# A change to a kernel

A Trainium2 kernel in Tile. Each change is traced through the code before it is run; then its result is given, and at the end why.

## The inputs

From the reference program:

~~~python
kernel_name = 'mk_pixart_seq_d1_seqx_r4_5fe24f'
~~~

The reference program's inputs, by name, type and shape:

~~~text
x: float32 [16, 256, 256]
cond_1024: float32 [16, 256]
ctx_1024: float32 [16, 256, 256]
L0_xcond_W_mod: float32 [256, 1536]
L0_xcond_b_mod: float32 [1536]
L0_xcond_W_qkv: float32 [256, 768]
L0_xcond_b_qkv: float32 [768]
L0_xcond_W_proj: float32 [256, 256]
L0_xcond_b_proj: float32 [256]
L0_xcond_W_qc: float32 [256, 256]
L0_xcond_b_qc: float32 [256]
L0_xcond_W_kvc: float32 [256, 512]
L0_xcond_b_kvc: float32 [512]
L0_xcond_W_cproj: float32 [256, 256]
L0_xcond_b_cproj: float32 [256]
L0_xcond_W_mlp1: float32 [256, 1024]
L0_xcond_b_mlp1: float32 [1024]
L0_xcond_W_mlp2: float32 [1024, 256]
L0_xcond_b_mlp2: float32 [256]
~~~

## The kernel

This version passes the check below. Parts that the changes do not touch are left out, as marked.

~~~python
from collections import defaultdict
from itertools import islice, zip_longest
from contextlib import ExitStack
import concourse.bass as bass
import concourse.tile as tile
from concourse import mybir
from concourse.masks import make_identity
from concourse._compat import with_exitstack
F32 = mybir.dt.float32
F32R = mybir.dt.float32r
AF = mybir.ActivationFunctionType
ALU = mybir.AluOpType
AX = mybir.AxisListType
P = 128
EPS = 1e-6
@with_exitstack
def pixart_block(
    ctx: ExitStack,
    tc: tile.TileContext,
    x, cond, ctxt,
    W_mod, b_mod, W_qkv, W_proj, b_proj, W_qc, W_kvc,
    W_cproj, b_cproj, W_mlp1, W_mlp2, b_mlp2, bias_rows,
    out,
):
    nc = tc.nc
    B, N, H = x.shape
    NH = 16
    HD = H // NH
    SCALE = HD ** -0.5
    NT = N // P
    KC = H // P
    MLP = W_mlp1.shape[1]
    NF = MLP // P
    class InOrder:
        def __init__(self, eng, on):
            self.eng, self.on = eng, on
        def __getattr__(self, op):
            f = getattr(self.eng, op)
            def issue(*a, **k):
                i = f(*a, **k)
                return tc.keep_in_program_order(i) if self.on else i
            return issue
    E_ = {'M': ((-46, -37, -26, -24, -20, -20, -18), (-24, -17, -10, -8, 1, 1, 1), (-3, 1, 4, 7, 9, 9, 9), (8, 11, 13, 15)), 'LN': {'s': 'pool', 'c': 'pool', 'q': 'pool'}, 'ON': (1, 1, 1), 'H': (7, 11, 14, 15), 'AP': 23, 'DV': (1, 2), 'E': (-14, -6, -2, 2), 'HP': (1, 0, 2), 'W1P': [(-9, 2), (-8, 2), (-7, 2), (-6, 2), (-4, 5), (-4, 7), (-3, 1), (-3, 5)], 'W2P': [(-4, 4), (-4, 7), (-3, 2), (-3, 4), (-3, 6), (-3, 7), (-2, 0), (-2, 2), (-2, 4), (-2, 6), (-1, 0)], 'PRE': 'z0qp z0kp load ld2 ld3 rest L0a L0b silu b9 brow turn b2 L0f scale hik lok T0t shift b1 T0h T0l hiq one0a loq hiv bk K0a K0m L1a L1n lov L2a L2b bq K0h K0x K0y L1e K0l K0s Q0a Q0m Q0h Q0x0 Q0y0a T1t Q0l Q0s0 Q0r ldm T1h V0a V0b z1qa T1l bv L2c z1kp L3a L3b L3p L3c K1a K1b', 'SL': {(-1, 0): 'Q1a Q1b K1x K1y K1l K1s', (-1, 1): 'T2t T2h T2p V1a Q1x Q1y Q1l Q1s', (-1, 2): 'V1b rest', (-1, 3): 'rest z2ka', (-1, 4): 'M0 rest one1 ld4', (-1, 5): 'K2a vone', (-1, 6): 'K2m z2qa', (-1, 7): 'cpm2 c1 one2', (0, 0): 'cpm0 rest', (0, 1): 'rest', (0, 4): 'rest', (1, 0): 'rest', (1, 2): 'rest', (1, 4): 'rest'}}
    PE = InOrder(nc.tensor, True)
    ACT, DVE, POOL, SP = (InOrder(e, True) for e in (nc.scalar, nc.vector, nc.gpsimd, nc.sync))
    const = ctx.enter_context(tc.tile_pool(name="const", bufs=1))
    work = ctx.enter_context(tc.tile_pool(name="work", bufs=2))
    dram = ctx.enter_context(tc.tile_pool(name="dram", bufs=2, space=bass.MemoryType.DRAM))
    psum = ctx.enter_context(tc.tile_pool(name="psum", bufs=2, space=bass.MemoryType.PSUM))
    LONG, SHORT = "gen", "tr"
    def ps_gen(name, tag=SHORT):
        return psum.tile([P, 512], F32, tag=tag, name=name, bufs=1 if tag == LONG else 3)
    zw = work.tile([P, 2, 256], F32, tag="R", name="zw", bufs=1)[:, 0]
    DVE.memset(zw, 0.0)
    wz = const.tile([P, P], F32, name="wz")
    DVE.memset(wz, 0.0)
    ident = const.tile([P, P], F32, name="ident")
    make_identity(nc, ident)
    mxs = const.tile([P, 4, 80], F32, name="mxs")
    POOL.memset(mxs, 0.0)
    mxs = [mxs[:, i] for i in range(4)]
    mhalf = const.tile([P, 2], F32, name="mhalf")
    POOL.memset(mhalf, -0.5)
    def gap(pool, n, name):
        pool.tile([P, n // 4], F32, tag=name, name=name, bufs=1)
    APART = 16
    big, qks = [], []
    for i in range(3):
        if i == 2:
            gap(const, 64, "gap_w2")
        t = const.tile([P, 16 * N + APART], F32R, name=f"big{i}")
        big.append(t[:, :16 * N].rearrange("p (s a n) -> p s a n", s=2, n=N))
        qks.append([t[:, c:c + 8 * N].rearrange("p (a n) -> p a n", n=N) for c in (0, 8 * N + APART)])
    vts = [const.tile([P, NT, NH, 32], F32, name=f"v{i}") for i in range(3)]
    wt = const.tile([P, 16 * H + 2 * APART], F32R, name="wself")
    wself = wt[:, :16 * H].rearrange("p (a h) -> p a h", h=H)
    wtok = wt[:, 8 * H + 2 * APART:].rearrange("p (a h) -> p a h", h=H)
    cb = const.tile([P, H], F32, name="cb")
    ones = cb[:8]
    DVE.memset(ones, 1.0)
    sw = work.tile([P, 2, 256], F32, tag="y", name="sw", bufs=1)
# ... lines 82 to 85 left out
    ct_ = work.tile([B, 2, H], F32, tag="qkh", name="c_sb", bufs=3)
# ... lines 87 to 89 left out
    X = {}
    def tok(ap, b):
        return ap[b].rearrange("(t p) h -> p t h", p=P)
    def load_x(b):
        X[b] = work.tile([P, NT, H], F32, tag="x", name=f"x_{b}", bufs=6)
        SP.dma_start(X[b], tok(x, b))
    brow = const.tile([32, P], F32, name="brow")
    def stage(w_ap, c0, name, tag="pt", bufs=5, t=None, q=SP):
        if t is None:
            t = work.tile([P, KC, H], F32, tag=tag, name=name, bufs=bufs)
        q.dma_start(t, w_ap[:, c0:c0 + H].rearrange("(k p) c -> p k c", p=P))
        return t
    def apart(w):
        return w.rearrange("p k (q c) -> p k c q", c=KC)
    def chunks_of(w):
        return w.rearrange("p k (c q) -> p k c q", c=KC)
    def split(hi, lo, src, eng=POOL, hp=0):
        (DVE, POOL, ACT)[E_['HP'][hp]].tensor_copy(hi, src) if E_['HP'][hp] < 2 else ACT.copy(hi, src)
        eng.tensor_tensor(lo, src, hi, ALU.subtract)
    def stage_rows(t, w_ap):
        for i in range(4):
            r = i % 2 * P + i // 2 * 64
            SP.dma_start(t[32 * i:32 * i + 32], w_ap[r:r + 64].rearrange("(g q) c -> q g c", q=32))
    def wtile(name, c):
        return [const.tile([P, KC, c], F32R, name=f"{name}{s}") for s in ("h", "l")]
# ... lines 115 to 118 left out
    cpT = const.tile([P, 12, B], F32, name="cpT")
    bqkv = const.tile([P, 6, B], F32, name="bqkv")
    sc1 = const.tile([P, 2, 2, B], F32, name="sc1")
    bT = const.tile([P, 32], F32, name="bT")
    bP = const.tile([P, 2, 2, KC], F32, name="bP")
    sT = const.tile([P, KC, B], F32, name="sT")
    gd = dram.tile([B, 4, H], F32, name="gd", bufs=1)
    cd = dram.tile([1, H], F32, name="cd", bufs=1)
    st = psum.tile([P, 2, 512], F32, tag="st", name="st", bufs=1)
    sp = psum.tile([P, 2, 512], F32, tag="s", name="s", bufs=1)
    spots = []
    def cols(dst, src, rhs, bias, name, stack=False, more=0.0):
        pst = st[:, len(spots) % 2, 2 * B * len(spots):]
        spots.append(name)
        n = 0
        for w in src:
            for t in range(w.shape[2] // P):
                for k in range(KC):
                    PE.matmul(pst[:, n * B:n * B + P], w[:, k, t::2] if stack else w[:, k, t * P:(t + 1) * P], rhs[:, k],
                              start=(k == 0), stop=(k == KC - 1))
                n += 1
        DVE.scalar_tensor_tensor(dst, pst[:, :n * B].rearrange("p (n b) -> p n b", b=B), more,
                                 bias.unsqueeze(2).to_broadcast([P, n, B]), ALU.add, ALU.add)
    def busy(n, where):
        for _ in range(n):
            PE.matmul(where[:, :P], zw[:, :P], zw[:, :P], start=True, stop=True)
    ts = [work.tile([P, 2, KC, H], F32, tag="pt", name=f"wf{i}", bufs=5) for i in range(3)]
    wm0, wm1, wk, wq, wv = (ts[i // 2][:, i % 2] for i in range(5))
    dummy = const.tile([P, 2], F32, name="dummy")
    def f_load():
        X[0] = work.tile([P, NT, H], F32, tag="x", name="x_0", bufs=6)
        ACT.dma_start(X[0], tok(x, 0))
        for i, r in enumerate((BQKV, BQC)):
            ACT.dma_start(bP[:, i], bias_rows[r:r + 4].rearrange("(s r) (q c) -> (r q) s c", r=2, c=KC))
        stage(W_mod, H, "", t=wm1)
        SP.dma_start(brow, bias_rows)
        stage(W_qkv, H, "", t=wk)
        stage(W_mod, 0, "", t=wm0)
        stage(W_qkv, 0, "", t=wq)
        load_x(1)
        stage(W_qkv, 2 * H, "", t=wv)
    def f_silu():
        ACT.activation(dummy, mhalf, AF.Tanh)
        ACT.activation(th, c_sb, AF.Tanh, scale=0.5)
        DVE.scalar_tensor_tensor(th, th, 1.0, c_sb, ALU.add, ALU.mult)
    def f_turn():
        pst = st[:, 1, 480:]
        for k in range(KC):
            PE.transpose(pst[:, k * B:(k + 1) * B], th[:, k * P:(k + 1) * P], ident[:B, :B])
        for dst in (sw[:, :, :B], sT):
            ACT.mul(dst, pst[:, :KC * B].rearrange("p (k b) -> p k b", k=KC), 0.5)
    def f_brow():
        pst = sp[:, 1, :32]
        PE.transpose(pst[:, :32], brow, ident[:32, :32])
        ACT.copy(bT, pst[:, :32])
    def f_scale():
        cols(sc1[:, 0], [wm1], sw, bT[:, BMOD + 2:BMOD + 4], "scale", more=1.0)
    def f_shift():
        cols(shT[:, :, :B], [wm0], sw, bT[:, BMOD:BMOD + 2], "shift")
    def f_b(i):
        w = (wq, wk, wv)[i]
        cols(bqkv[:, 2 * i:2 * i + 2], [w], shT, bP[:, 0, i] if i < 2 else bT[:, BQKV + 4:BQKV + 6],
             "b" + "qkv"[i], i < 2)
    def f_hi(i):
        src, dst = (wq, wk, wv)[i], (Wq, Wk, Wv)[i][0]
        if i < 2:
            src, dst = apart(src), chunks_of(dst)
        ACT.copy(dst, src)
    def f_lo(i):
        w = (Wq, Wk, Wv)[i]
        if i < 2:
            POOL.tensor_tensor(chunks_of(w[1]), apart((wq, wk)[i]), chunks_of(w[0]), ALU.subtract)
        else:
            POOL.tensor_tensor(w[1], wv, w[0], ALU.subtract)
    def f_mod_load():
        for k, w in ((0, wm0), (2, wm1)):
            stage(W_mod, (3 + k // 2) * H, "", t=w)
    def f_mod(k):
        pst = ps_gen(f"cpm{k}", SHORT)
        for n in range(KC):
            for i in range(KC):
                PE.matmul(pst[:, n * B:(n + 1) * B], (wm0, wm1)[k // 2][:, i, n * P:(n + 1) * P], sT[:, i],
                          start=(i == 0), stop=(i == KC - 1))
        DVE.tensor_tensor(cpT[:, 6 + k:8 + k], pst[:, :KC * B].rearrange("p (n b) -> p n b", b=B),
                          bT[:, BMOD + 6 + k:BMOD + 8 + k].unsqueeze(2).to_broadcast([P, KC, B]), ALU.add)
        if k:
            DVE.tensor_scalar(sc1[:, 1], cpT[:, 8:10], 1.0, None, ALU.add)
    def setup_rest():
        gb = work.tile([B, 2, 2, H], F32, tag="pt", name="gb", bufs=5)
        gA, bb = gb[:, 0], gb[:, 1]
        cs = work.tile([1, 2, H], F32, tag="xg", name="cs")
# ... lines 210 to 219 left out
        ACT.copy(gA[:, 0], pst[:B, :H])
        POOL.tensor_tensor(gA[:, 0], gA[:, 0], bb[:, 0], ALU.add)
        yield
        pst = ps_gen("ps_pb")
        for k in range(KC):
            PE.matmul(pst[:B, :H], bqkv[:, 4 + k], wp[:, k], start=(k == 0), stop=(k == KC - 1))
        ACT.copy(gA[:, 1], pst[:B, :H])
        POOL.tensor_tensor(gA[:, 1], gA[:, 1], bb[:, 1], ALU.add)
        POOL.tensor_tensor(gA[:, 1], gA[:, 1], gA[:, 0], ALU.mult)
        SP.dma_start(gd[:, 0:2], gA)
# ... lines 230 to 235 left out
        ACT.copy(cs, pst[:1, :H])
        POOL.tensor_tensor(bc, cs, bc, ALU.add)
        SP.dma_start(cd, bc)
        yield
# ... lines 240 to 254 left out
    def layernorm(src, name):
        o = Box()
        def stats():
            o.st = work.tile([P, NT, 6], F32, tag="bnst", bufs=4, name=f"st_{name}")
            for t in range(NT):
                DVE.bn_stats(o.st[:, t], src()[:, t])
        def rstd(power=True):
            o.mv = work.tile([P, NT, 2], F32, tag="bnmv", bufs=4, name=f"mv_{name}")
            for t in range(NT):
                DVE.bn_aggr(o.mv[:, t], o.st[:, t])
            o.rs = work.tile([P, NT], F32, tag="rstd", bufs=4, name=f"rs_{name}")
            if power:
                o.pow()
        def pow():
            POOL.tensor_scalar(o.rs, o.mv[:, :, 1], EPS, None, ALU.add)
            POOL.tensor_tensor(o.rs, o.rs, mhalf, ALU.pow)
        def apply(eng=E_['LN'].get(name[0])):
            o.xn = work.tile([P, NT, H], F32, tag="xn", name=f"xn_{name}", bufs=3)
            for t in range(NT):
                if eng == "act":
                    ACT.activation(o.xn[:, t], src()[:, t], AF.Identity, bias=o.nb[:, t:t + 1],
                                   scale=o.rs[:, t:t + 1])
                else:
                    (DVE if eng == "dve" else POOL).tensor_scalar(
                        o.xn[:, t], src()[:, t], o.mv[:, t, 0:1], o.rs[:, t:t + 1],
                        ALU.subtract, ALU.mult)
        def apply_half(t, eng=POOL):
            if t == 0:
                o.xn = work.tile([P, NT, H], F32, tag="xn", name=f"xn_{name}", bufs=3)
                eng.tensor_scalar(o.xn[:, t], src()[:, t], o.mv[:, t, 0:1], o.rs[:, t:t + 1],
                                   ALU.subtract, ALU.mult)
            else:
                ACT.activation(o.xn[:, t], src()[:, t], AF.Identity, bias=o.nb[:, t:t + 1],
                               scale=o.rs[:, t:t + 1])
        def rstd_bias():
            rstd(False)
            o.nb = work.tile([P, NT], F32, tag="rstd", name=f"nb_{name}", bufs=4)
            DVE.tensor_scalar(o.nb, o.mv[:, :, 0], -1.0, None, ALU.mult)
            pow()
            POOL.tensor_tensor(o.nb, o.nb, o.rs, ALU.mult)
        o.rstd_bias = rstd_bias
        def apply_bias():
            o.nb = work.tile([P, NT], F32, tag="rstd", name=f"nb_{name}", bufs=4)
            DVE.scalar_tensor_tensor(o.nb, o.mv[:, :, 0], -1.0, o.rs, ALU.mult, ALU.mult)
        o.apply_half, o.apply_bias = apply_half, apply_bias
        def stat(t):
            if t == 0:
                o.st = work.tile([P, NT, 6], F32, tag="bnst", bufs=4, name=f"st_{name}")
            DVE.bn_stats(o.st[:, t], src()[:, t])
        o.steps, o.pow, o.stat = [stats, rstd, apply], pow, stat
        return o
    def transposed(src, name, scale=None, pool=False):
        o = Box()
        def place():
            o.ps = ps_gen(f"psT_{name}", SHORT)
        def turn(fs=range(KC)):
            if len(fs) == KC:
                place()
            for f in fs:
                for t in range(NT):
                    PE.transpose(o.ps[:, f * N + t * P:f * N + (t + 1) * P],
                                 src()[:, t, f * P:(f + 1) * P], ident)
        def half(h, behind=None):
            rows = slice(64 * h, 64 * h + 64)
            for f in range(KC):
                for t in range(NT):
                    c = f * N + t * P + 64 * h
                    i = PE.transpose(o.ps[:, c:c + 64], src()[rows, t, f * P:(f + 1) * P], ident[rows, rows])
                    if behind is not None:
                        tc.add_manual_dep(i.ins, behind.ins.name, mybir.DependencyInfo(
                            mybir.DependencyClass.Sync, mybir.DependencyReason.DATA), reason="lanes of one bank")
                        behind = None
                    yield i
        o.half = half
        def high():
            hi = work.tile([P, KC, N], F32R, tag="xTh", name=f"xTh_{name}", bufs=4)
            lo = work.tile([P, KC, N], F32R, tag="xTl", name=f"xTl_{name}", bufs=4)
            o.xT = (hi, lo)
            if scale is None:
                ACT.copy(hi.rearrange("p k n -> p (k n)"), o.ps)
            else:
                for f in range(KC):
                    ACT.activation(hi[:, f], o.ps[:, f * N:(f + 1) * N], AF.Identity, scale=scale[f])
        def low():
            hi, lo = o.xT
            if scale is None:
                DVE.tensor_tensor(lo.rearrange("p k n -> p (k n)"), o.ps,
                                  hi.rearrange("p k n -> p (k n)"), ALU.subtract)
            else:
                for f in range(KC):
                    DVE.scalar_tensor_tensor(lo[:, f], o.ps[:, f * N:(f + 1) * N], scale[f],
                                             hi[:, f], ALU.mult, ALU.subtract)
        def full():
            o.y = work.tile([P, KC, N], F32, tag="y", name=f"y_{name}", bufs=1)
            if scale is None:
                ACT.copy(o.y.rearrange("p k n -> p (k n)"), o.ps)
            else:
                for f in range(KC):
                    ACT.activation(o.y[:, f], o.ps[:, f * N:(f + 1) * N], AF.Identity, scale=scale[f])
        def rest_pool():
            hi, lo = o.xT
            POOL.tensor_tensor(lo, o.y, hi, ALU.subtract)
        def low_pool():
            full()
            rest_pool()
        o.full, o.rest_pool, o.place = full, rest_pool, place
        o.parts = [turn, high, low]
        o.low_pool = low_pool
        o.turn, o.high, o.low = turn, high, low_pool if pool else low
        return o
    def mm3(dst, W, f, xT):
        n = 0
        for k in range(KC):
            for a, b in ((W[0], xT[0]), (W[0], xT[1]), (W[1], xT[0])):
                PE.matmul(dst, a[:, k, f * P:(f + 1) * P], b[:, k],
                          start=(n == 0), stop=(n == 3 * KC - 1))
                n += 1
    def mm3_tok(dst, xT, t, W, kn=KC, start=True, stop=True):
        n = 0
        for k in range(kn):
            for a, b in ((xT[0], W[0]), (xT[0], W[1]), (xT[1], W[0])):
                PE.matmul(dst, a[:, k, t * P:(t + 1) * P], b[:, k],
                          start=(start and n == 0), stop=(stop and n == 3 * kn - 1))
                n += 1
    def lane(o, half):
        rows = slice(half * 64, half * 64 + 64)
        for low in (False, True):
            for f in range(2):
                for k in range(KC):
                    for a, b in (((1, 0),) if low else ((0, 0), (0, 1))):
                        xT, W = o.src.xT, o.W
                        x_, w_ = xT[a][rows, k], W[b][rows, k]
                        if o.tok:
                            x_ = x_[:, f * P:(f + 1) * P]
                        else:
                            w_ = w_[:, f * P:(f + 1) * P]
                        i = PE.matmul(o.ps[:, f * N:(f + 1) * N], *((x_, w_) if o.tok else (w_, x_)),
                                      start=o.fresh, stop=(half == 1 and low and k == KC - 1),
                                      skip_group_check=True)
                        if half and o.behind:
                            tc.add_manual_dep(i.ins, o.behind.ins.name, mybir.DependencyInfo(
                                mybir.DependencyClass.Sync, mybir.DependencyReason.DATA), reason="lanes of one bank")
                            o.behind = None
                        o.fresh = False
                        yield
    def begin_of(x):
        x.ps, x.fresh, x.behind = ps_gen(f"ps_{x.name}", LONG if x.tok else SHORT), True, None
    def side_by_side(x, y):
        return [lane(o, half) if o else iter(()) for half, o in enumerate((x, y))]
    def lanes(x, y):
        if x:
            begin_of(x)
        return zip_longest(*side_by_side(x, y))
    def uneven(pair, n0=12, n1=12):
        run(zip_longest(*(islice(p, n) for p, n in zip(pair, (n0, n1)))))
    def run(steps, n=12):
        for _ in islice(steps, n):
            pass
    def to_stack(W, src, bias, dst, which, name):
        o = Box()
        lo_row = (2, 1)[which]
        o.W, o.src, o.tok, o.name = W, src, False, name
        def first():
            o.ps = ps_gen(f"ps_{name}", SHORT)
            mm3(o.ps[:, 0:N], W, 0, src.xT)
        def third():
            mm3(o.ps[:, N:], W, 1, src.xT)
        def second():
            third()
            high()
        def high():
            o.hi = work.tile([P, KC, N], F32R, tag="qkh", name=f"h_{name}", bufs=3)
            for f in range(KC):
                i = ACT.activation(o.hi[:, f], o.ps[:, f * N:(f + 1) * N], AF.Identity, bias=bias[f])
                if f == 0:
                    o.copied = i
        def low():
            if name == "k0":
                gap(work, 64, "gap_l")
            o.lo = work.tile([P, KC, N], F32R, tag="qkl", name=f"l_{name}", bufs=3)
            if name == "k0":
                gap(work, 192 + 128, "gap_mx")
            for f in range(KC):
                DVE.scalar_tensor_tensor(o.lo[:, f], o.ps[:, f * N:(f + 1) * N], bias[f], o.hi[:, f],
                                         ALU.add, ALU.subtract)
        def low_pool():
            o.lo = work.tile([P, KC, N], F32R, tag="qkl", name=f"l_{name}", bufs=3)
            y = work.tile([P, KC, N], F32, tag="y", name=f"y_{name}", bufs=1)
            for f in range(KC):
                ACT.activation(y[:, f], o.ps[:, f * N:(f + 1) * N], AF.Identity, bias=bias[f])
            POOL.tensor_tensor(o.lo, y, o.hi, ALU.subtract)
        def send(part, q=SP):
            row = (0, 3 - lo_row, lo_row)[part]
            q.dma_start(dst[row:row + 4 * 31 + 1:4].bitcast(F32), (o.hi if part < 2 else o.lo).bitcast(F32))
        def send_some(part, gs, q=SP):
            row, src = (0, 3 - lo_row, lo_row)[part], o.hi if part < 2 else o.lo
            for g in gs:
                q.dma_start(dst[row:row + 4 * 31 + 1:4, 2 * g:2 * g + 2].bitcast(F32),
                            src[g:g + 4 * 31 + 1:4].bitcast(F32))
        o.send, o.send_some = send, send_some
        o.parts = [first, second, low]
        o.third = third
        o.low_pool = low_pool
        o.high, o.low = high, low
        o.send_high = lambda: [send(part) for part in range(2)]
        o.send_low = lambda: send(2)
        o.steps = [first, second]
        return o
    def to_v(W, src, vt, name):
        o = Box()
        o.W, o.src, o.tok, o.name = W, src, True, f"v_{name}"
        def first():
            o.ps = ps_gen(f"psv_{name}", LONG)
            mm3_tok(o.ps[:, 0:H], src.xT, 0, W)
        def second():
            mm3_tok(o.ps[:, H:], src.xT, 1, W)
            keep()
        def keep():
            ACT.copy(vt[:, :, :, 0:2 * HD:2], o.ps.rearrange("p (t h i) -> p t h i", t=NT, h=NH))
        o.steps = [first, second]
        o.keep = keep
        return o
    X1 = {}
    G = {}
    X2d = dram.tile([B, N, H], F32, name="x2d", bufs=1)
    def load(u):
        if u.kind == "s":
            load_x(u.b)
        else:
            u.ct = work.tile([P, NT, H], F32, tag="c", name=f"c_{u.b}")
            SP.dma_start(u.ct, tok(ctxt, u.b))
    def bc_t(ap):
        return ap.unsqueeze(1).to_broadcast([P, NT, H])
    def build_pre(u):
        b = u.b
        if u.kind == "s":
            ln = layernorm(lambda: X[b], f"s{b}")
            u.ln = [ln]
            T = transposed(lambda: ln.xn, f"s{b}", [sc1[:, 0, f, b:b + 1] for f in range(KC)])
            u.T = [T]
            u.K = to_stack(Wk, T, [bqkv[:, 2 + f, b:b + 1] for f in range(KC)], u.k, 1, f"k{b}")
            u.Q = to_stack(Wq, T, [bqkv[:, f, b:b + 1] for f in range(KC)], u.q, 0, f"q{b}")
            u.V = to_v(Wv, T, u.v, f"s{b}")
        else:
            lc = layernorm(lambda: u.ct, f"c{b}")
            lx = layernorm(lambda: X1[b], f"q{b}")
            u.ln = [lc, lx]
            Tc = transposed(lambda: lc.xn, f"c{b}", pool=True)
            Tx = transposed(lambda: lx.xn, f"q{b}", pool=True)
            u.T = [Tc, Tx]
            u.K = to_stack(Wkc, Tc, [bP[:, 1, 1, f:f + 1] for f in range(KC)], u.k, 1, f"kc{b}")
            u.Q = to_stack(Wqc, Tx, [bP[:, 1, 0, f:f + 1] for f in range(KC)], u.q, 0, f"qc{b}")
            u.V = to_v(Wvc, Tc, u.v, f"c{b}")
    def build_post(u):
        b, name = u.b, f"{u.kind}{u.b}"
        W = Wp if u.kind == "s" else Wcp
        o = Box()
        def begin():
            if u.kind == "c":
                return
            G[b] = work.tile([P, 2, H], F32, tag="g", name=f"g_{b}", bufs=3)
            SP.dma_start(G[b].rearrange("p a h -> p (a h)"),
                         gd[b, 0:2].rearrange("a h -> (a h)").partition_broadcast(P))
        def gate():
            if u.kind == "c":
                return
            o.xg = work.tile([P, NT, H], F32, tag="xg", name=f"xg_{b}")
            POOL.tensor_tensor(o.xg, X[b], bc_t(G[b][:, 1]), ALU.add)
        def pull_sums(G):
            if G == 0:
                o.U = work.tile([P, KC, N], F32, tag="U", name=f"U_{name}")
                o.S = work.tile([P, 32], F32, tag="S", name=f"S_{name}")
            SP.dma_start(o.S[64 * G:64 * G + 64], u.oT[1:98:32, G])
        def pull_values(G):
            SP.dma_start(o.U[64 * G:64 * G + 64], u.oT[0:P - 1:2, G])
        def pull(G):
            pull_sums(G)
            pull_values(G)
        o.pull_sums, o.pull_values = pull_sums, pull_values
        def recip():
            DVE.reciprocal(o.S, o.S)
        def spread():
            o.rd = dram.tile([2, 4, 2 * N], F32, tag="rd", name=f"rd_{name}")
            SP.dma_start(o.rd, o.S)
        def back():
            o.R = work.tile([P, KC, N], F32, tag="R", name=f"R_{name}", bufs=1)
            SP.dma_start(o.R, o.rd.rearrange("g h n -> (g h) n").unsqueeze(1).to_broadcast([8, HD, 2 * N]))
        def norm(eng=POOL):
            eng.tensor_tensor(o.U, o.U, o.R, ALU.mult)
        aT = Box()
        def high(eng=POOL):
            aT.xT = [work.tile([P, KC, N], F32R, tag=f"xT{c}", name=f"xT{c}_a{name}", bufs=4) for c in "hl"]
            eng.tensor_copy(aT.xT[0], o.U)
        def low(eng=POOL):
            eng.tensor_tensor(aT.xT[1], o.U, aT.xT[0], ALU.subtract)
        def proj(t, tag=LONG):
            if t == 0:
                o.ps = ps_gen(f"psP_{name}", tag)
            mm3_tok(o.ps[:, t * H:(t + 1) * H], aT.xT, t, W)
        def end():
            t1 = work.tile([P, NT, H], F32, tag="t1", name=f"t1_{name}")
            o.t1 = t1
            ACT.copy(t1.rearrange("p t h -> p (t h)"), o.ps)
        def add():
            t1 = o.t1
            if u.kind == "s":
                POOL.tensor_tensor(t1, t1, bc_t(G[b][:, 0]), ALU.mult)
                X1[b] = work.tile([P, NT, H], F32, tag="x1", name=f"x1_{b}", bufs=6)
                POOL.tensor_tensor(X1[b], o.xg, t1, ALU.add)
            else:
                POOL.tensor_tensor(t1, t1, X1[b], ALU.add)
                o.out = t1
        def store():
            if u.kind == "c":
                SP.dma_start(tok(X2d, b), o.out)
        o.W, o.src, o.tok, o.name = W, aT, True, f"P_{name}"
        o.begin, o.gate, o.proj, o.end, o.add, o.store = begin, gate, proj, end, add, store
        o.pull, o.recip, o.spread, o.back, o.norm, o.high, o.low = pull, recip, spread, back, norm, high, low
        o.added = False
        u.post = o
    def heads(g):
        return [(par, 2 * g + j) for j in range(2) for par in range(2)]
# ... lines 577 to 598 left out
    def place_of_max(u, g):
        four = lambda w: w[:, :16].rearrange("p (r a t) -> p r a t", r=2, a=4)
        if u.n == 0 and g < 4:
            return four(mxs[2 + g // 2]), slice(2 * (g % 2), 2 * (g % 2) + 2)
        if g in (1, 2):
            return four(mxs[u.n % 2]), slice(2 * g - 2, 2 * g)
        w = mxs[2 + (u.n - (g == 0)) % 2][:, :16].rearrange("p (i r a t) -> p i r a t", i=2, r=2, a=2)
        return w[:, int(g == 0)], slice(0, 2)
    def m_part(u, hf):
        pst = ps_gen(f"psm_{u.n}_{hf}", SHORT)[:16, :P]
        PE.transpose(pst, mxs[2 + hf][:, :16], ident)
        m_row(pst, (u, 4 * hf, 4))
    def m_half(w, pst, h):
        rows = slice(64 * h, 64 * h + 64)
        PE.transpose(pst[:w.shape[1], rows], w[rows], ident[rows, rows])
    def m_row(pst, *parts):
        m = work.tile([16, P], F32R, tag="m", name="m", bufs=1)
        ACT.mul(m[:pst.shape[0]], pst, -1.0)
        row = 0
        for u, pair, n in parts:
            SP.dma_start(u.q[63:P:64, pair:pair + n, :].bitcast(F32), m[row:row + 4 * n].bitcast(F32))
            row += 4 * n
    def t_part(u, pair, par):
        for c in range(NT):
            PE.matmul(st[:, par, c * N:(c + 1) * N],
                      u.k[par * 64:par * 64 + 64, pair, c * P:(c + 1) * P],
                      u.q[par * 64:par * 64 + 64, pair, :], start=True, stop=True)
            if c == 0:
                yield
        yield
    def exp(u, pair):
        u.pt[pair] = work.tile([P, 2, NT, N], F32, tag="pt", name=f"pt_{u.n}_{pair}", bufs=5)
        ACT.activation(u.pt[pair].rearrange("p r c n -> p (r c n)"), st.rearrange("p r n -> p (r n)"),
                       AF.Exp, scale=SCALE)
    later = []
    def exps():
        for f in later:
            f()
        later.clear()
    def in_turn(*pieces):
        for _ in range(2):
            for f in pieces:
                next(f)
    def begin_o(u, g):
        if u.at_g != g:
            u.at_g = g
            u.po = ps_gen(f"o_{u.n}_{g}", SHORT).rearrange("p (g n) -> p g n", g=2)
    def av_part(u, g):
        if g % 2 == 0:
            begin_o(u, g)
        for c in range(NT):
            for h in range(4):
                par, pair = h // 2, 2 * g + h % 2
                PE.matmul(u.po[h * 32:(h + 1) * 32, g % 2], u.v[:, c, par * 8 + pair], u.pt[pair][:, par, c],
                          start=(c == 0), stop=(c == NT - 1), tile_position=(0, h * 32))
        if g == 3:
            o_out(u, 1)
    def o_out(u, half):
        if True:
            if half == 0:
                u.oT = work.tile([P, 2, 2, N], F32, tag="oT", name=f"oT_{u.n}", bufs=1)
            ACT.copy(u.oT[:, half].rearrange("p g n -> p (g n)"), u.po.rearrange("p g n -> p (g n)"))
    AHEAD = 5
# ... lines 662 to 666 left out
    units = []
    for n, (kind, b) in enumerate(seq):
        u = Box()
        u.n, u.kind, u.b = n, kind, b
        u.v = vts[n % 3]
        u.q, u.k = qks[n % 3]
        u.pt = {}
        u.ready, u.at_g = False, None
        units.append(u)
    nu = len(units)
    M = {}
    order = [0] + list(range(2, B)) + [1]
    def mlp_load(b):
        m = M[b] = Box()
        m.h, m.hT = {}, {}
        m.xt = work.tile([P, NT, H], F32, tag="x", name=f"x2_{b}", bufs=6)
        SP.dma_start(m.xt, tok(X2d, b))
        m.ln = layernorm(lambda: m.xt, f"m{b}")
    def mlp_bias(b):
        POOL.tensor_tensor(M[b].xt, M[b].xt, bc_t(cb), ALU.add)
    def mlp_stats(b):
        M[b].ln.steps[0]()
        M[b].ln.steps[1]()
    def mlp_apply(b):
        M[b].ln.steps[2]("pool" if b < 2 else "dve")
    def mlp_residual(b):
        m = M[b]
        m.g = work.tile([P, 2, H], F32, tag="g", name=f"gm_{b}", bufs=3)
        SP.dma_start(m.g.rearrange("p a h -> p (a h)"),
                     gd[b, 2:4].rearrange("a h -> (a h)").partition_broadcast(P))
        m.xg = work.tile([P, NT, H], F32, tag="xg", name=f"xmg_{b}")
        DVE.tensor_tensor(m.xg, m.xt, bc_t(m.g[:, 1]), ALU.add)
    def mlp_T(b):
        m = M[b]
        pst = m.ps = ps_gen(f"psT_m{b}", SHORT if b == 2 else LONG)
        for f in range(KC):
            for t in range(NT):
                PE.transpose(pst[:, f * N + t * P:f * N + (t + 1) * P],
                             m.ln.xn[:, t, f * P:(f + 1) * P], ident)
    def mlp_xT(b, f):
        m = M[b]
        if f == 0:
            m.y = work.tile([P, KC, N], F32, tag="y", name=f"xTf_m{b}", bufs=1)
            m.xT = [work.tile([P, KC, N], F32R, tag=f"xT{c}", name=f"xT{c}_m{b}", bufs=4) for c in "hl"]
        y, (hi, lo), src = m.y, m.xT, m.ps[:, f * N:(f + 1) * N]
        DVE.tensor_scalar(y[:, f], src, sc1[:, 1, f, b:b + 1], cpT[:, 6 + f, b:b + 1], ALU.mult, ALU.add)
        if b not in E_['DV']:
            ACT.activation(hi[:, f], src, AF.Identity, bias=cpT[:, 6 + f, b:b + 1], scale=sc1[:, 1, f, b:b + 1])
        elif f == KC - 1:
            DVE.tensor_copy(hi, y)
        if f == KC - 1:
            (DVE if b else POOL).tensor_tensor(lo, y, hi, ALU.subtract)
    def mlp_x0(b):
        mlp_xT(b, 0)
    def mlp_x1(b):
        mlp_xT(b, 1)
    NCH = NF // 2
    def in_values(i, t):
        return vts[i][:, t].rearrange("p h i -> p (h i)").rearrange("p (j n) -> p j n", j=2)
    def mlp_first(b, c, park=None):
# ... lines 727 to 729 left out
        if park is not None:
            if isinstance(park[0], str):
                kept = work.tile([P, 2, N], F32, tag=park[0], name=f"hk_{b}_{c}", bufs=park[1])
            else:
                kept = in_values(*park)
            for j in range(2):
                f = BM1 + 2 * c + j
                if b or c == NCH - 1:
                    DVE.tensor_scalar(kept[:, j], ph[:, j], bT[:, f:f + 1], None, ALU.add)
                else:
                    ACT.activation(kept[:, j], ph[:, j], AF.Identity, bias=bT[:, f:f + 1])
            ph = kept
        M[b].h[c] = ph
    def mlp_ahead(b, c):
        ph = M[b].h.pop(c)
        hf = work.tile([P, 2, N], F32, tag="pt", name=f"hf_{b}_{c}", bufs=5)
        hh, hl = (big[0][:, i, 2 * c:2 * c + 2] for i in range(2))
        ACT.activation(hf, ph, AF.Gelu_apprx_tanh)
        yield
        ACT.activation(hh, ph, AF.Gelu_apprx_tanh)
        POOL.tensor_tensor(hl, hf, hh, ALU.subtract)
        M[b].hT[c] = (hh, hl)
        yield
    def mlp_gelu(b, c):
# ... lines 754 to 756 left out
        hf = work.tile([P, 2, N], F32, tag="pt", name=f"hf_{b}_{c}", bufs=5)
        hh = work.tile([P, 2, N], F32R, tag="qkh", name=f"hh_{b}_{c}", bufs=3)
        hl = work.tile([P, 2, N], F32R, tag="qkl", name=f"hl_{b}_{c}", bufs=3)
        for dst in (hf, hh):
# ... lines 761 to 763 left out
            for j in range(2):
                f = BM1 + 2 * c + j
                ACT.activation(dst[:, j], ph[:, j], AF.Gelu_apprx_tanh, bias=bT[:, f:f + 1])
        POOL.tensor_tensor(hl, hf, hh, ALU.subtract)
        M[b].hT[c] = (hh, hl)
    def mlp_second(b, c):
# ... lines 770 to 778 left out
        elif c == NCH - 1:
            t1 = work.tile([P, NT, H], F32, tag="t1", name=f"mt_{b}")
            for t in range(NT):
                DVE.tensor_tensor(t1[:, t], m.po[t], m.g[:, 0], ALU.mult)
            y = work.tile([P, NT, H], F32, tag="x1", name=f"y_{b}", bufs=6)
            DVE.tensor_tensor(y, m.xg, t1, ALU.add)
            SP.dma_start(tok(out, b), y)
    def mlp_last(b):
        m = M[b]
        t1 = work.tile([P, NT, H], F32, tag="t1", name=f"mt_{b}")
        y = work.tile([P, NT, H], F32, tag="x1", name=f"y_{b}", bufs=6)
        for t in range(NT):
            DVE.tensor_tensor(t1[:, t], m.po[t], m.g[:, 0], ALU.mult)
            DVE.tensor_tensor(y[:, t], m.xg[:, t], t1[:, t], ALU.add)
            SP.dma_start(tok(out, b)[:, t], y[:, t])
    W1P, W2P = E_['W1P'], E_['W2P']
    W1 = [wself[:, 8 * i:8 * i + 8].rearrange("p (k c) h -> p k (c h)", k=KC) for i in range(2)]
    W2 = [big[2][:, 0], big[2][:, 1]]
    def mlp_w1():
        wf = []
        SP.dma_start(cb, cd[0].partition_broadcast(P))
        for j in range(4):
            wf.append(stage(W_mlp1, j * H, f"w1_{j}", "x", 6))
            yield
        for j in range(4):
            c = slice(j * H, (j + 1) * H)
            split(W1[0][:, :, c], W1[1][:, :, c], wf[j], hp=1)
            yield
    def mlp_w2():
        wgm = stage(W_mod, 5 * H, "wgm", "g", 3)
        gB, bb = [work.tile([B, 2, H], F32, tag="c", name=n) for n in ("gB", "bb2")]
# ... lines 810 to 813 left out
        for j in range(4):
            wf.append(work.tile([P, 2, H], F32, tag="x", name=f"w2_{j}", bufs=6))
# ... lines 816 to 820 left out
        yield
        DVE.tensor_tensor(gB[:, 0], pst[:B, :H], bb[:, 0], ALU.add)
        POOL.tensor_tensor(gB[:, 1], bb[:, 1], gB[:, 0], ALU.mult)
        SP.dma_start(gd[:, 2:4], gB)
# ... lines 825 to 830 left out
    at = defaultdict(list)
    w1, w2, rest = mlp_w1(), mlp_w2(), setup_rest()
    u0, u1 = units[:2]
    def one_rows(i, q=SP):
        for par in range(2):
            q.dma_start(qks[i][1][par * 64 + 63:par * 64 + 64].bitcast(F32), ones)
    u2 = units[2]
    word = {}
    for n, v in (("0", u0), ("1", u1), ("2", u2)):
# ... lines 840 to 848 left out
        word["T" + n + "a"] = lambda v=v: (v.T[0].turn(), v.T[0].high())
        word["T" + n + "b"] = v.T[0].low
    for n, v in (("0", u0), ("1", u1), ("2", u2)):
        word["T" + n + "t"], word["T" + n + "h"], word["T" + n + "l"] = v.T[0].parts
# ... lines 853 to 895 left out
    for i in range(3):
        for n, f in (("b", f_b), ("hi", f_hi), ("lo", f_lo)):
            word[n + "qkv"[i]] = lambda f=f, i=i: f(i)
    for w in E_['PRE'].split():
# ... lines 900 to 902 left out
    ACT.on, POOL.on, SP.on = E_['ON']
    at_end = defaultdict(list)
    def end(p, f, *a):
        at_end[p // 16 - 1, p % 16].append(lambda: f(*a))
    for b, ps in enumerate(E_['M']):
        for p, f in zip(ps, (mlp_load, mlp_bias, mlp_stats, mlp_apply, mlp_T, mlp_x0, mlp_x1)):
            end(p, f, b)
    for c, p in enumerate(E_['E']):
# ... lines 911 to 913 left out
    def unit(n):
        return units[n] if 0 <= n < nu else None
    def visit(n, k, home=sp, between=None):
        v, e = unit(n + 1), k
        s = []
        if v:
            s = [s_tile(v, e // 2, par, e % 2, par, home) for par in range(2)]
        if n < 0:
            in_turn(*s)
            return
        t = [t_part(units[n], k, par) for par in range(2)]
        in_turn(*s)
        if between:
            between()
        in_turn(*t)
        later.append(lambda: exp(units[n], k))
    held = {}
    def after(a, b):
        tc.add_manual_dep(a.ins, b.ins.name, mybir.DependencyInfo(
            mybir.DependencyClass.Sync, mybir.DependencyReason.DATA), reason="lanes of one bank")
    def in_order(*steps):
        for f in steps:
            i = next(f)
        return i
    def one_and_other(T, pair):
        t = held["T"]
        last = in_order(pair[1], t, pair[1], t)
        mark = DVE.memset(wz[:1, :1], 0.0)
        after(mark, last)
        uneven(pair, 9, 9)
        held["T"] = T.half(1, mark)
    def spare(n, gate=True):
        p1, _, p3 = (v and v.post for v in map(unit, (n - 1, n - 2, n - 3)))
        if p3 and not p3.added:
            p3.add()
        if p1 and gate:
            p1.gate()
    def beat(n, k):
        if n < 0:
            visit(n, k, (st, sp)[k % 2])
            return
        cur, prev, nxt = unit(n), unit(n - 1), unit(n + 1)
        q2, q3, q4 = (v if v and v.n >= m else None
                      for v, m in zip(map(unit, (n + 2, n + 3, n + 4)), (1, 2, 3)))
        p1, p2, p3 = (v and v.post for v in map(unit, (n - 1, n - 2, n - 3)))
        alone = n > nu - 3
        lc = q4 if q4 and q4.kind == "c" else None
        ls = q4 if q4 and q4.kind == "s" else None
        lx = q3 if q3 and q3.kind == "c" else None
        late = lc and lc.b in (0, B - 1)
        if k == 0 and q2:
            q2.K.high()
            q2.K.send_high()
        if k == 2 and q2 and n:
            q2.V.keep()
        if k == 4 and q2:
            q2.Q.high()
            q2.Q.send_high()
        if k == 6:
            if q2 and not n:
                q2.V.keep()
            if p2 and not alone:
                p2.end()
        T0, T1 = q3 and q3.ready and q3.T[0], lx and lx.T[1]
        if k in (2, 3):
            parts = [(cur, 6, 2)] * (n > 0) + [(nxt, 0, 2)] * bool(nxt)
            w, rows_ = mxs[2 + n % 2][:, 8 * (n == 0):], slice(0, 8 * len(parts))
        elif k in (6, 7) and nxt:
            parts, w, rows_ = [(nxt, 2, 4)], mxs[nxt.n % 2], slice(0, 16)
        else:
            parts = None
        if k == 1 and T0:
            T0.place()
            begin_of(q2.Q)
            q2.V.behind = q2.K.copied
            held["QV"] = side_by_side(q2.Q, q2.V)
            held["T"] = T0.half(0)
            in_order(held["T"], held["QV"][1], held["T"])
        if k == 5 and q3 and p2:
            if T1:
                T1.place()
            begin_of(q3.K)
            p2.behind = q2.Q.copied
            held["KP"] = side_by_side(q3.K, p2)
            if T1:
                held["T"] = T1.half(0)
                in_order(held["T"], held["KP"][1], held["T"])
            else:
                uneven(held["KP"], 1, 1)
        def between():
            T, x = (T0, "QV") if k == 2 else (T1, "KP") if k == 6 else (None, None)
            if T:
                t, p = held["T"], held[x][0]
                in_order(p, t, t, p, t, t, p)
            if k in (2, 6) and parts:
                begin_o(cur, 0 if k == 2 else 2)
                m_half(w, cur.po[:, 1, :P], 1)
        visit(n, k, between=between)
        if k == 0:
            exps()
            if prev:
                av_part(prev, 3)
            if n == 0:
                m_part(cur, 1)
            if prev:
                p1.pull_sums(1)
            if q2:
                q2.K.low()
                q2.K.send_low()
            if p2:
                p2.norm()
                p2.high()
                p2.low()
        elif k == 1:
            exps()
            if T0:
                one_and_other(T0, held["QV"])
            else:
                run(lanes(q2 and q2.Q, q2 and n and q2.V))
            if prev:
                p1.pull_values(1)
            v = unit(n + 5)
            if v and n:
                load(v)
            if n > 6:
                cur.post.begin()
            if 3 < n < nu - 3:
                unit(n - 4).post.store()
            if lc:
                lc.ln[0].steps[0]()
            if lx:
                if lx.b in (0, B - 1):
                    lx.ln[1].steps[0]()
                lx.ln[1].steps[1]()
                lx.ln[1].steps[2]()
        elif k == 2:
            exps()
            if cur:
                av_part(cur, 0)
            if q3 and not T0:
                q3.T[0].turn()
            if ls:
                ls.ln[0].steps[0]()
            elif prev:
                p1.recip()
                p1.spread()
            if not (q3 and q3.kind == "c"):
                spare(n)
        elif k == 3:
            if q3:
                q3.T[0].high()
                if q3.kind == "c" and n < nu - 4:
                    q3.T[0].full()
            exps()
            m_half(w, cur.po[:, 1, :P], 0)
            if alone and p2:
                p2.proj(0)
                p2.proj(1)
            elif n:
                run(lanes(p2, q2 and q2.Q))
            else:
                run(lanes(q2.V, q2.Q))
            m_row(cur.po[rows_, 1, :P], *parts)
            if q3 and q3.kind == "s":
                q3.T[0].low()
            if prev and ls:
                p1.recip()
                p1.spread()
            if lx and n == nu - 4:
                lx.T[0].parts[2]()
        elif k == 4:
            exps()
            if alone:
                p2.end()
            if cur:
                av_part(cur, 1)
            if q2:
                q2.Q.low()
                q2.Q.send_low()
            if q3 and q3.kind == "c":
                if n < nu - 4:
                    q3.T[0].rest_pool()
                spare(n, not lc)
        elif k == 5:
            exps()
            if q3 and p2:
                if T1:
                    one_and_other(T1, held["KP"])
                else:
                    uneven(held["KP"], 11, 11)
            else:
                run(lanes(q3 and q3.K, (None if alone else p2) if n else q2.V))
            if cur:
                o_out(cur, 0)
            for l_ in (lc, ls):
                if l_:
                    l_.ln[0].steps[1]()
                    l_.ln[0].steps[2]()
                    l_.ready = True
            if prev:
                p1.back()
        elif k == 6:
            exps()
            if lx:
                lx.T[1].high()
            if cur:
                if n < 7:
                    cur.post.begin()
                av_part(cur, 2)
                cur.post.pull(0)
            if q3 and p2:
                q3.vk = lanes(q3.V, q3.K)
                run(q3.vk, 0 if T1 else 1)
            if p3 and not nxt:
                p3.store()
            if lx:
                if lc:
                    p1.gate()
                    if not late:
                        lc.ln[1].steps[0]()
        elif k == 7:
            exps()
            if lx:
                lx.T[1].parts[2]()
            if nxt:
                m_half(w, cur.po[:, 1, :P], 0)
            run(q3.vk if q3 and p2 else lanes(q3 and q3.V, q3 and q3.K))
            if nxt:
                m_row(cur.po[rows_, 1, :P], *parts)
                if p3 and n > nu - 5:
                    p3.store()
            if late:
                p2.add()
                p2.added = True
            elif lc and not lx:
                lc.ln[1].steps[0]()
            if n == 0:
                load(unit(5))
            if n == nu - 1:
                p2.add()
                p2.store()
    for n in range(-1, nu):
        ACT.on = E_['ON'][0] or n >= nu - 1
        for k in range(8):
            beat(n, k)
            for f in at[n, k]:
                f()
            if (n - nu, k) in W1P:
                next(w1, None)
            if (n - nu, k) in W2P:
                next(w2, None)
            for q in (2 * k, 2 * k + 1):
                for f in at_end[n - nu, q]:
                    f()
    last = units[-1]
    ACT.activation(dummy, mhalf, AF.Gelu_apprx_tanh)
    av_part(last, 3)
    o, o1 = last.post, units[-2].post
    pst = iter([lambda: o.pull(1), lambda: [f(DVE) for f in (o1.norm, o1.high, o1.low)],
                lambda: (o.recip(), o.spread()), lambda: o1.proj(0, SHORT), lambda: o1.proj(1),
                lambda: (o1.end(), o1.add(), o1.store(), o.back()), lambda: None,
                o.norm, o.high, o.low, lambda: None,
                lambda: o.proj(0, SHORT), lambda: o.proj(1), lambda: (o.end(), o.add(), o.store())])
    chunks = [(b, c) for b in order for c in range(NCH)]
    own = len(chunks) - NCH
    ahead = (f for c in range(NCH) for f in mlp_ahead(1, c))
    mlp_first(*chunks[4])
    mlp_gelu(*chunks[0])
    next(pst)()
    mlp_first(*chunks[5])
    next(pst)()
    for i, (b, c) in enumerate(chunks):
        ACT.on = i < E_['AP']
        if i + 1 < len(chunks):
            mlp_gelu(*chunks[i + 1])
        if c == 0 and 1 < b < B - 1:
            mlp_T(b + 1)
            mlp_x0(b + 1)
            mlp_x1(b + 1)
        if i > 3 and i + 2 < own:
            mlp_first(*chunks[i + 2])
        if i > 0:
# ... lines 1196 to 1211 left out
_P = 'L0_xcond_'
_INS = ['x', 'cond_1024', 'ctx_1024'] + [_P + n for n in (
    'W_mod', 'b_mod', 'W_qkv', 'W_proj', 'b_proj', 'W_qc', 'W_kvc',
    'W_cproj', 'b_cproj', 'W_mlp1', 'W_mlp2', 'b_mlp2')] + ['bias_rows']
_OUTS = [((16, 256, 256), 'float32')]
def _layout(inputs):
    import numpy as _np
    def heads_inner(a):
        s = a.shape
        return a.reshape(s[:-1] + (s[-1] // 128, 8, 16)).swapaxes(-1, -2).reshape(s)
# ... lines 1222 to 1229 left out
def kernel(**inputs):
# ... lines 1231 to 1237 left out
    for name, a in _layout(inputs).items():
        arrays[f"in_{name}_dram"] = a
        args.append(nc.dram_tensor(f"in_{name}_dram", a.shape, _mybir.dt.from_np(a.dtype), kind="ExternalInput").ap())
    for i, (shape, dtype) in enumerate(_OUTS):
        dt = _mybir.dt.from_np(_np.dtype(dtype))
        args.append(nc.dram_tensor(f"out_{i}_dram", shape, dt, kind="ExternalOutput").ap())
# ... lines 1244 to 1248 left out
~~~

## The check

Each version is built for the chip and then run in the instruction-level simulator with its race detector on. The run must end, and the outputs must be finite and agree with the reference within bounds. A version can fail by a data race, a semaphore race, a deadlock, NaN or inf, wrong values, a read of memory that it has not written, or a refusal by the build. The simulator fills memory that was never written with NaN and refuses most reads of bytes that still belong to an earlier tile. Tile gives a tile its slot at its first write; tiles of one tag take their slots in the order in which the code first writes them, while other ready work may be reordered; a deadlock over slots is found when the kernel is built.

## Change 1, to the kernel above

~~~diff
--- before.py
+++ after.py
@@ -452,6 +452,15 @@
                 q.dma_start(dst[row:row + 4 * 31 + 1:4, 2 * g:2 * g + 2].bitcast(F32),
                             src[g:g + 4 * 31 + 1:4].bitcast(F32))
         o.send, o.send_some = send, send_some
+        def whole():
+            y = work.tile([P, KC, N], F32, tag="y", name=f"y_{name}", bufs=1)
+            o.y = y[:, 1]
+            ACT.activation(o.y, o.ps[:, N:], AF.Identity, bias=bias[1])
+        def low_shared():
+            o.lo = work.tile([P, KC, N], F32R, tag="qkl", name=f"l_{name}", bufs=3)
+            DVE.scalar_tensor_tensor(o.lo[:, 0], o.ps[:, 0:N], bias[0], o.hi[:, 0], ALU.add, ALU.subtract)
+            POOL.tensor_tensor(o.lo[:, 1], o.y, o.hi[:, 1], ALU.subtract)
+        o.whole, o.low_shared = whole, low_shared
         o.parts = [first, second, low]
         o.third = third
         o.low_pool = low_pool
@@ -1011,6 +1020,8 @@
         visit(n, k, between=between)
         if k == 0:
             exps()
+            if q2:
+                q2.K.whole()
             if prev:
                 av_part(prev, 3)
             if n == 0:
@@ -1018,7 +1029,7 @@
             if prev:
                 p1.pull_sums(1)
             if q2:
-                q2.K.low()
+                q2.K.low_shared()
                 q2.K.send_low()
             if p2:
                 p2.norm()
@@ -1073,12 +1084,12 @@
                 run(lanes(p2, q2 and q2.Q))
             else:
                 run(lanes(q2.V, q2.Q))
+            if prev and ls:
+                p1.recip()
+                p1.spread()
             m_row(cur.po[rows_, 1, :P], *parts)
             if q3 and q3.kind == "s":
                 q3.T[0].low()
-            if prev and ls:
-                p1.recip()
-                p1.spread()
             if lx and n == nu - 4:
                 lx.T[0].parts[2]()
         elif k == 4:
@@ -1088,7 +1099,8 @@
             if cur:
                 av_part(cur, 1)
             if q2:
-                q2.Q.low()
+                q2.Q.whole()
+                q2.Q.low_shared()
                 q2.Q.send_low()
             if q3 and q3.kind == "c":
                 if n < nu - 4:
~~~

### Trace

1. The hunks in order.
- Hunk 1 defines `whole` and `low_shared` in `to_stack`. `whole` takes a tile of tag "y" (`bufs=1`, [128, 2, 256] fp32) and ScalarE writes `y[:, 1]` from PSUM `o.ps[:, N:]`. `low_shared` takes a "qkl" tile (`bufs=3`); VectorE writes `o.lo[:, 0]` from `o.ps[:, 0:N]`, GpSimd writes `o.lo[:, 1]` from `o.y` and `o.hi[:, 1]`.
- Hunk 2 calls `q2.K.whole()` at k == 0, before `av_part(prev, 3)`.
- Hunk 3 replaces `q2.K.low()` by `q2.K.low_shared()` at k == 0.
- Hunk 4 moves `p1.recip()` and `p1.spread()` ahead of `m_row` and `q3.T[0].low()` at k == 3. It touches `o.S` and the DRAM tag "rd".
- Hunk 5 replaces `q2.Q.low()` by `q2.Q.whole()` and `q2.Q.low_shared()` at k == 4.

2. Operand legality. H = N = 256, KC = 2, so `o.ps` has 512 columns and `o.ps[:, N:]` is columns 256 to 511, matching `y[:, 1]` of [128, 256]. `bias[1]` is a [128, 1] slice. The GpSimd instruction reads `o.y` and `o.hi[:, 1]` and writes `o.lo[:, 1]`, all tiles of `work` in SBUF, so the rule in the Trainium skill, "PSUM — Partial Sum Buffer", that GpSimd cannot touch PSUM is met. The VectorE instruction is the f = 0 trip of the old `low`, with one PSUM input. The values hold: `o.y` is ps + bias, and `lo[:, 1] = o.y - hi[:, 1]`. Only the written half `y[:, 1]` is read. Tags "y" and "qkl" keep their sizes of 2 KiB.

3. The gaps in `low`. `gap` runs only `if name == "k0"`. `q2` requires `v.n >= 1` at `unit(n + 2)` with n ≥ 0, so q2 is unit 2 or later and its K is never named "k0". No gap is lost.

4. PSUM bank of K at k == 0. ScalarE reads the bank in `high`, then in `whole`; VectorE reads columns 0 to 255 of the same bank in `low_shared`. Two engines on one bank collide, reads included. Both go through the one tile `o.ps`, and Tile serializes same-bank pairs of two engines within a tensor, in trace order: `whole`, then the VectorE read. `o.hi` was written by `q2.K.high()` at the top of the beat. That closes the collision.

5. Tag "y" at k == 0. Who holds the single slot? Holders from the previous n include `full()` at k == 3, read by `rest_pool()` at k == 4, and the new `q2.Q.whole()` at k == 4, read by `low_shared()`; `lx.T[1].parts[2]()` at k == 7, where `o.parts = [turn, high, low]` holds the VectorE `low`, takes no "y". The early tile `sw` has tag "y" and is read by `f_scale` and `f_shift`, both named in 'PRE'. `mlp_xT` tiles are written and read by `mlp_x0` and `mlp_x1`; for b = 0 the points -20 and -20 put both in the same `at_end` list, (-3, 12), at k == 6. The K tile is written at k == 0 and read by GpSimd later in k == 0. Its lifetime overlaps nothing printed.

6. Tag "y" across k == 3 and k == 4. At k == 3 the code runs `if q3.kind == "c" and n < nu - 4: q3.T[0].full()`. `full` does `o.y = work.tile([P, KC, N], F32, tag="y", ..., bufs=1)` and ScalarE writes it with `ACT.copy`. Call this tile A. Its only reader is `rest_pool`: `POOL.tensor_tensor(lo, o.y, hi, ALU.subtract)`, traced at k == 4 under `if n < nu - 4: q3.T[0].rest_pool()`.

7. New order at k == 4. The code now traces:
- `q2.Q.whole()`: ScalarE writes tile B, tag "y".
- `q2.Q.low_shared()`: GpSimd reads B in `POOL.tensor_tensor(o.lo[:, 1], o.y, o.hi[:, 1], ...)`.
- `q2.Q.send_low()`.
- `q3.T[0].rest_pool()`: GpSimd reads A.

Can B get the one slot? It needs A released, and A is released only after `rest_pool` has read it. If GpSimd were free to reorder, `rest_pool` could run first.

8. Is GpSimd held in program order? `POOL` is `InOrder(nc.gpsimd, True)`, and `ACT.on, POOL.on, SP.on = E_['ON']` with `'ON': (1, 1, 1)` leaves it on. The main loop changes only `ACT.on`. Every `POOL` call is therefore wrapped in `tc.keep_in_program_order(i)`. The chain is:
- the write of B needs the slot, which needs `rest_pool` done;
- `rest_pool` stands behind the `low_shared` subtract on GpSimd;
- that subtract needs the write of B.

This is a closed cycle. In the old code `q2.Q.low()` ran on VectorE alone and took no "y" tile, so nothing stood between A's write and A's read on that tag.

9. Does a trip meet the conditions? It needs q2 present, q3 of kind "c", and n < nu - 4. `seq` is left out (lines 662 to 666). The printed code gives B = 16 with a self unit and a cross unit per batch, so nu = 32, and q3 = `unit(n + 3)` with n < 28 spans units 3 to 30. At most three cross units fall outside that span (units 0 to 2 precede it, unit 31 follows it, and the word table treats units 0 to 2 through `T[0]`). With 16 cross units, at least 12 lie inside. On each such trip q2 = `unit(n + 2)` exists with n + 2 ≥ 1. A middle trip with q3 a cross unit writes A at k == 3 and asks for B at k == 4. On n = 28 the cross path uses `lx.T[0].parts[2]()` and no "y", and on n = 30 and 31 q2 is absent. The first trip with a cross q3 meets the cycle.

10. Hunk 4. `recip` reads `o.S`, written by `pull(0)` at k == 6 of the previous n and `pull_sums(1)` at k == 0. Both are traced earlier, so all 128 partitions are written. `spread` writes a fresh "rd" tile that `back` reads at k == 5. On the sync queue `spread` now precedes the `m_row` DMAs; `m_row` depends on the transposes into `cur.po` and on `ACT.mul`, neither of which feeds `o.S`. On VectorE `recip` precedes `q3.T[0].low()`, and its inputs come from k == 0 or earlier. No new wait points backwards.

11. Weighing. Steps 2 to 5 and 10 close: operands are legal, values match, and no unwritten bytes are read. Step 8 is a cycle over the single "y" slot together with the forced GpSimd order, and it holds on every schedule for any trip with a cross q3 and n < nu - 4. A deadlock over slots is found when the kernel is built, before any simulation could show another fault. The forecast is a deadlock.

Verdict before the run: it deadlocks (chance of passing: 5 in 100).

### Result

The version deadlocked.

~~~text
DeadlockException: Deadlock detected!
Tile y_q5_1609 (needed by I-1610, InstActivation from kernel.py::40) is waiting for a slot of tag 'y' of pool 'work' (bufs=1); all of that tag's slots are held by y_c0_1548.
Tile ps_kc0_1619 (needed by I-1639, InstMatmult from kernel.py::40) is waiting for a slot of tag 'tr' of pool 'psum' (bufs=3); all of that tag's slots are held by o_3_0_1517, psT_q0_1618, ps_q5_1451.
If the tiles on a line above must be live at the same time, raise bufs= for their tag or give some of them another tag.
  line 1256, in kernel: with _tile.TileContext(nc, schedule_with_timeline_sim=True) as tc:
~~~

## Why change 1 failed

Another version passed the same check. Against the failing version:

~~~diff
--- before.py
+++ after.py
@@ -1096,6 +1096,8 @@
             exps()
             if alone:
                 p2.end()
+            if q3 and q3.kind == "c" and n < nu - 4:
+                q3.T[0].rest_pool()
             if cur:
                 av_part(cur, 1)
             if q2:
@@ -1103,8 +1105,6 @@
                 q2.Q.low_shared()
                 q2.Q.send_low()
             if q3 and q3.kind == "c":
-                if n < nu - 4:
-                    q3.T[0].rest_pool()
                 spare(n, not lc)
         elif k == 5:
             exps()
~~~

Tag "y" has `bufs=1`. At k == 3 `q3.T[0].full()` writes `y_c0_1548` into that slot. Its only reader is `rest_pool`, `POOL.tensor_tensor(lo, o.y, hi, ALU.subtract)`. The change puts `q2.Q.whole()` and `q2.Q.low_shared()` ahead of that reader at k == 4. `whole` writes `y_q5_1609` (I-1610), which needs the slot, and the slot is freed only once `rest_pool` has read. `rest_pool` stands behind the GpSimd subtract of `low_shared`, because `'ON': (1, 1, 1)` leaves `tc.keep_in_program_order` on for `POOL`. That subtract needs `y_q5_1609`, so the cycle is closed.

The slot wait comes from the message, and the forced order comes from the code. With q5 as q2 and `o_3_0_1517` of unit 3 live, n is 3 and q3 is unit 6, the cross unit c0.

The 'tr' line is likely a consequence: `ps_q5_1451` cannot be released while I-1610, one of its readers, is stuck. In the original kernel `q2.Q.low()` ran on VectorE and took no "y" tile, so nothing on that tag came between `full` and `rest_pool`.

The repair moves `q3.T[0].rest_pool()` ahead of `q2.Q.whole()` and removes the later call. `y_c0_1548` is then read before the next "y" tile is written, so the two lifetimes no longer overlap. This cures the cycle.

On a chip. The build stops while the instructions are being ordered, so no program exists and nothing reaches a chip.

The trace in hindsight. Step 8 decided it, built on steps 6 and 7. Step 9's bounds hold but are loose: "At most three cross units fall outside that span" and "at least 12 lie inside". With n < nu - 4, q3 stops at unit nu - 2, so four units lie outside: 0 to 2 and the last. The message puts c0 at unit 6, so at most one cross unit lies outside, leaving 15 or more of 16 inside. That step's nu = 32 rested on the left-out `seq`. The result settles that such a trip exists and that the first is n = 3, with `y_q5_1609` waiting on `y_c0_1548`. Step 5 misreads the points of b = 0: -20 and -20 belong to `mlp_T` and `mlp_x0`, and `mlp_x1` stands at -18, in the list (-3, 14) at k == 7. Both calls still fall after k == 4 of n = nu - 3 and before the next k == 0, so the conclusion of that step stands.

To carry over. When a change adds a tile under a `bufs=1` tag, list every earlier tile of that tag whose last read is traced after the new write. Then check whether an engine held in program order puts that read behind a reader of the new tile.
